# Residual seed of the FFN accumulator in a fused post-LN decoder layer (attention, mLSTM cross-attention, mixture of experts)

A Trainium2 kernel in Tile, reviewed for correctness before it was run.

## The reference

~~~python
import numpy as np
import jax
import jax.numpy as jnp
def _softmax(x, axis=-1):
    return jax.nn.softmax(x, axis=axis)
def _gelu(x):
    return jax.nn.gelu(x, approximate=True)
def _silu(x):
    return jax.nn.silu(x)
def _sigmoid(x):
    return jax.nn.sigmoid(x)
def _layernorm(x, axis=-1, eps=1e-05):
    m = jnp.mean(x, axis=axis, keepdims=True)
    v = jnp.var(x, axis=axis, keepdims=True)
    return (x - m) / jnp.sqrt(v + eps)
def _scatter_add(tgt, idx, src, axis=0):
    return tgt.at[idx].add(src)
def _segment_sum(src, seg, n):
    return jax.ops.segment_sum(src, seg, n)
kernel_name = 'mk_decoder_postln_d1_seqx_r8_5a9664'
def setup_inputs(seed: int=0):
    np.random.seed(seed)
    _w = jnp.asarray
    def _rec_inputs():
        import jax
        import jax.numpy as jnp
        _rk = jax.random.key(seed)
        x = -0.0002928 + 1 * jax.random.normal(jax.random.fold_in(_rk, 1), (64, 64, 128), jnp.float32)
        _lenS = 64 - jax.random.randint(jax.random.fold_in(_rk, 7), (64,), 0, max(1, 64 // 4) + 1, jnp.int32)
        _lenS2 = 64 - jax.random.randint(jax.random.fold_in(_rk, 8), (64,), 0, max(1, 64 // 4) + 1, jnp.int32)
        _ctx_1024P = jax.random.normal(jax.random.fold_in(_rk, 11), (64, 16, 128), jnp.float32)
        _ctx_1024c = jax.random.dirichlet(jax.random.fold_in(_rk, 511), 0.3 * jnp.ones((16,), jnp.float32), (64, 64))
        _ctx_1024t = jnp.einsum('bsk,bkd->bsd', _ctx_1024c, _ctx_1024P)
        _ctx_1024t = _ctx_1024t * jax.lax.rsqrt(jnp.mean(jnp.square(_ctx_1024t)) + 1e-12) * 0.953939
        ctx_1024 = -1.39393e-06 + 0.999914 * (_ctx_1024t + 0.3 * jax.random.normal(jax.random.fold_in(_rk, 611), (64, 64, 128), jnp.float32))
        return (x, ctx_1024)
    x, ctx_1024 = _rec_inputs()
    def _L0_attn_setup():
        import jax, jax.numpy as jnp
        import numpy as np
        DIM = 128
        HEADS = 8
        DIM_QK = 64
        MAX_POS = 10
        SCALE = DIM_QK ** (-0.5)
        key = jax.random.key(seed)
        ks = jax.random.split(key, 6)
        b, n = (4, 256)
        x = jax.random.normal(ks[0], (b, n, DIM), dtype=jnp.float32)
        mask = jnp.ones((b, n), dtype=bool)
        s = DIM ** (-0.5)
        W_qk = jax.random.normal(ks[1], (DIM, DIM_QK * HEADS * 2), dtype=jnp.float32) * s
        W_v = jax.random.normal(ks[2], (DIM, DIM), dtype=jnp.float32) * s
        W_out = jax.random.normal(ks[3], (DIM, DIM), dtype=jnp.float32) * s
        b_out = jnp.zeros((DIM,), dtype=jnp.float32)
        conv = jax.random.normal(ks[4], (HEADS, 2 * MAX_POS + 1), dtype=jnp.float32) * 0.02
        return {'x': x, 'mask': mask, 'W_qk': W_qk, 'W_v': W_v, 'W_out': W_out, 'b_out': b_out, 'conv': conv}
    _L0_attn_all = _L0_attn_setup()
    _L0_attn_in = {k: v for k, v in _L0_attn_all.items() if k in ('mask', 'W_qk', 'W_v', 'W_out', 'b_out', 'conv')}
    del _L0_attn_all
    def _L0_xattn_setup():
        import math
        import jax, jax.numpy as jnp
        import numpy as np
        B, S, H, NH = (2, 256, 128, 4)
        DH = H // NH
        def _mlstm_parallel(qh, kh, vh, ig, fg, eps=1e-06):
            b, nh, s, dh = qh.shape
            log_f = jax.nn.log_sigmoid(fg)
            pcs = jnp.pad(jnp.cumsum(log_f, axis=-1), ((0, 0), (0, 0), (1, 0)))
            mat = pcs[..., :, None] - pcs[..., None, :]
            ltr = jnp.tril(jnp.ones((s, s), dtype=bool))
            log_fg_matrix = jnp.where(ltr, mat[..., 1:, 1:], -jnp.inf)
            log_D = log_fg_matrix + ig[..., None, :]
            max_log_D = jnp.max(log_D, axis=-1, keepdims=True)
            D = jnp.exp(log_D - max_log_D)
            qk = jnp.einsum('bhsd,bhtd->bhst', qh, kh) / math.sqrt(dh)
            C = qk * D
            normalizer = jnp.maximum(jnp.abs(C.sum(axis=-1, keepdims=True)), jnp.exp(-max_log_D))
            Cn = C / (normalizer + eps)
            return jnp.einsum('bhst,bhtd->bhsd', Cn, vh)
        key = jax.random.key(seed)
        ks = jax.random.split(key, 8)
        gate_std = 1.0 / math.sqrt(3 * H)
        return {'q': jax.random.normal(ks[0], (B, S, H), jnp.float32), 'k': jax.random.normal(ks[1], (B, S, H), jnp.float32), 'v': jax.random.normal(ks[2], (B, S, H), jnp.float32), 'w_igate': jax.random.normal(ks[3], (NH, 3 * H), jnp.float32) * gate_std, 'b_igate': jax.random.normal(ks[4], (NH,), jnp.float32) * 0.1, 'w_fgate': jax.random.normal(ks[5], (NH, 3 * H), jnp.float32) * gate_std, 'b_fgate': jnp.linspace(3.4, 6.0, NH, dtype=jnp.float32), 'ln_weight': jnp.zeros((H,), jnp.float32)}
    _L0_xattn_all = _L0_xattn_setup()
    _L0_xattn_in = {k: v for k, v in _L0_xattn_all.items() if k in ('w_igate', 'b_igate', 'w_fgate', 'b_fgate', 'ln_weight')}
    del _L0_xattn_all
    def _L0_ffn_setup():
        import jax, jax.numpy as jnp
        import numpy as np
        H, F, E_SHARED, E_ROUTED, K = (128, 512, 1, 8, 2)
        def _expert(x, w_up, w_down):
            h = jax.nn.gelu(jnp.einsum('bsh,hf->bsf', x, w_up), approximate=False)
            return jnp.einsum('bsf,fh->bsh', h, w_down)
        key = jax.random.key(seed)
        ks = jax.random.split(key, 6)
        x = jax.random.normal(ks[0], (4, 256, H), dtype=jnp.float32)
        s = 0.02
        shared_up = jax.random.normal(ks[1], (E_SHARED, H, F), dtype=jnp.float32) * s
        shared_down = jax.random.normal(ks[2], (E_SHARED, F, H), dtype=jnp.float32) * s
        routed_up = jax.random.normal(ks[3], (E_ROUTED, H, F), dtype=jnp.float32) * s
        routed_down = jax.random.normal(ks[4], (E_ROUTED, F, H), dtype=jnp.float32) * s
        router_w = jax.random.normal(ks[5], (H, E_ROUTED), dtype=jnp.float32) * s
        return {'x': x, 'shared_up': shared_up, 'shared_down': shared_down, 'routed_up': routed_up, 'routed_down': routed_down, 'router_w': router_w}
    _L0_ffn_all = _L0_ffn_setup()
    _L0_ffn_in = {k: v for k, v in _L0_ffn_all.items() if k in ('shared_up', 'shared_down', 'routed_up', 'routed_down', 'router_w')}
    del _L0_ffn_all
    return {'x': x, 'ctx_1024': ctx_1024, 'L0_attn_mask': _L0_attn_in['mask'], 'L0_attn_W_qk': _L0_attn_in['W_qk'], 'L0_attn_W_v': _L0_attn_in['W_v'], 'L0_attn_W_out': _L0_attn_in['W_out'], 'L0_attn_b_out': _L0_attn_in['b_out'], 'L0_attn_conv': _L0_attn_in['conv'], 'L0_xattn_w_igate': _L0_xattn_in['w_igate'], 'L0_xattn_b_igate': _L0_xattn_in['b_igate'], 'L0_xattn_w_fgate': _L0_xattn_in['w_fgate'], 'L0_xattn_b_fgate': _L0_xattn_in['b_fgate'], 'L0_xattn_ln_weight': _L0_xattn_in['ln_weight'], 'L0_ffn_shared_up': _L0_ffn_in['shared_up'], 'L0_ffn_shared_down': _L0_ffn_in['shared_down'], 'L0_ffn_routed_up': _L0_ffn_in['routed_up'], 'L0_ffn_routed_down': _L0_ffn_in['routed_down'], 'L0_ffn_router_w': _L0_ffn_in['router_w']}
def reference(x, ctx_1024, L0_attn_mask, L0_attn_W_qk, L0_attn_W_v, L0_attn_W_out, L0_attn_b_out, L0_attn_conv, L0_xattn_w_igate, L0_xattn_b_igate, L0_xattn_w_fgate, L0_xattn_b_fgate, L0_xattn_ln_weight, L0_ffn_shared_up, L0_ffn_shared_down, L0_ffn_routed_up, L0_ffn_routed_down, L0_ffn_router_w):
    import jax
    import jax.numpy as jnp
    def _L0_attn_ref(x, mask, W_qk, W_v, W_out, b_out, conv):
        import jax, jax.numpy as jnp
        import numpy as np
        DIM = 128
        HEADS = 8
        DIM_QK = 64
        MAX_POS = 10
        SCALE = DIM_QK ** (-0.5)
        b, n, _ = x.shape
        h, dqk = (HEADS, DIM_QK)
        dv = DIM // h
        qk = x @ W_qk
        q, k = jnp.split(qk, 2, axis=-1)
        v = x @ W_v
        q = q.reshape(b, n, h, dqk).transpose(0, 2, 1, 3)
        k = k.reshape(b, n, h, dqk).transpose(0, 2, 1, 3)
        v = v.reshape(b, n, h, dv).transpose(0, 2, 1, 3)
        dots = jnp.einsum('bhid,bhjd->bhij', q, k) * SCALE
        seq = jnp.arange(n)
        dist = jnp.clip(seq[None, :] - seq[:, None], -MAX_POS, MAX_POS) + MAX_POS
        bias = conv[:, dist]
        attn = jax.nn.softmax(dots + bias[None], axis=-1)
        out = jnp.einsum('bhij,bhjd->bhid', attn, v)
        out = out.transpose(0, 2, 1, 3).reshape(b, n, h * dv)
        return out @ W_out + b_out
    def _L0_xattn_ref(q, k, v, w_igate, b_igate, w_fgate, b_fgate, ln_weight):
        import math
        import jax, jax.numpy as jnp
        import numpy as np
        B, S, H, NH = (2, 256, 128, 4)
        DH = H // NH
        def _mlstm_parallel(qh, kh, vh, ig, fg, eps=1e-06):
            b, nh, s, dh = qh.shape
            log_f = jax.nn.log_sigmoid(fg)
            pcs = jnp.pad(jnp.cumsum(log_f, axis=-1), ((0, 0), (0, 0), (1, 0)))
            mat = pcs[..., :, None] - pcs[..., None, :]
            ltr = jnp.tril(jnp.ones((s, s), dtype=bool))
            log_fg_matrix = jnp.where(ltr, mat[..., 1:, 1:], -jnp.inf)
            log_D = log_fg_matrix + ig[..., None, :]
            max_log_D = jnp.max(log_D, axis=-1, keepdims=True)
            D = jnp.exp(log_D - max_log_D)
            qk = jnp.einsum('bhsd,bhtd->bhst', qh, kh) / math.sqrt(dh)
            C = qk * D
            normalizer = jnp.maximum(jnp.abs(C.sum(axis=-1, keepdims=True)), jnp.exp(-max_log_D))
            Cn = C / (normalizer + eps)
            return jnp.einsum('bhst,bhtd->bhsd', Cn, vh)
        b, s, h = q.shape
        nh = b_igate.shape[0]
        dh = h // nh
        gin = jnp.concatenate([q, k, v], axis=-1)
        ig = jnp.einsum('bsd,hd->bhs', gin, w_igate) + b_igate[None, :, None]
        fg = jnp.einsum('bsd,hd->bhs', gin, w_fgate) + b_fgate[None, :, None]
        qh = q.reshape(b, s, nh, dh).transpose(0, 2, 1, 3)
        kh = k.reshape(b, s, nh, dh).transpose(0, 2, 1, 3)
        vh = v.reshape(b, s, nh, dh).transpose(0, 2, 1, 3)
        hst = _mlstm_parallel(qh, kh, vh, ig, fg)
        mean = hst.mean(axis=-1, keepdims=True)
        var = hst.var(axis=-1, keepdims=True)
        hn = (hst - mean) / jnp.sqrt(var + 1e-05)
        scale = (1.0 + ln_weight).reshape(nh, dh)
        hn = hn * scale[None, :, None, :]
        return hn.transpose(0, 2, 1, 3).reshape(b, s, h)
    def _L0_ffn_ref(x, shared_up, shared_down, routed_up, routed_down, router_w):
        import jax, jax.numpy as jnp
        import numpy as np
        H, F, E_SHARED, E_ROUTED, K = (128, 512, 1, 8, 2)
        def _expert(x, w_up, w_down):
            h = jax.nn.gelu(jnp.einsum('bsh,hf->bsf', x, w_up), approximate=False)
            return jnp.einsum('bsf,fh->bsh', h, w_down)
        shared_out = jnp.zeros_like(x)
        for i in range(E_SHARED):
            shared_out = shared_out + _expert(x, shared_up[i], shared_down[i])
        probs = jax.nn.softmax(jnp.einsum('bsh,he->bse', x, router_w), axis=-1)
        top_k_prob, top_k_idx = jax.lax.top_k(probs, K)
        onehot = jax.nn.one_hot(top_k_idx, E_ROUTED, dtype=x.dtype)
        gates = jnp.einsum('bsk,bske->bse', top_k_prob, onehot)
        routed_out = jnp.zeros_like(x)
        for e in range(E_ROUTED):
            y = _expert(x, routed_up[e], routed_down[e])
            routed_out = routed_out + gates[..., e:e + 1] * y
        return shared_out + routed_out + x
    x = _layernorm(x + _L0_attn_ref(x, L0_attn_mask, L0_attn_W_qk, L0_attn_W_v, L0_attn_W_out, L0_attn_b_out, L0_attn_conv), axis=-1)
    x = _layernorm(x + _L0_xattn_ref(x, ctx_1024, ctx_1024, L0_xattn_w_igate, L0_xattn_b_igate, L0_xattn_w_fgate, L0_xattn_b_fgate, L0_xattn_ln_weight), axis=-1)
    x = _layernorm(x + _L0_ffn_ref(x, L0_ffn_shared_up, L0_ffn_shared_down, L0_ffn_routed_up, L0_ffn_routed_down, L0_ffn_router_w), axis=-1)
    return x
_drawn_inputs = setup_inputs
def setup_inputs(seed=0):
    import zlib
    import numpy as np
    out = dict(_drawn_inputs(seed))
    spreads = {'L0_attn_b_out': (0.0, 0.1), 'L0_xattn_ln_weight': (0.0, 0.1)}
    factors = {'L0_attn_conv': 8.0,
     'L0_xattn_b_igate': 58.737,
     'L0_ffn_routed_up': 8.0,
     'L0_ffn_routed_down': 8.0,
     'L0_ffn_router_w': 8.0,
     'L0_ffn_shared_up': 3.49,
     'L0_ffn_shared_down': 3.404}
    for name, (base, spread) in spreads.items():
        noise = np.random.default_rng([zlib.crc32(name.encode()), seed]).standard_normal(out[name].shape)
        drawn = base * np.exp(spread * noise) if base else spread * noise
        out[name] = jnp.asarray(drawn.astype(out[name].dtype))
    for name, factor in factors.items():
        out[name] = (out[name] * factor).astype(out[name].dtype)
    return out
~~~

## The kernel before

This version gave wrong values:

~~~text
output 0 (64, 64, 128): relative error 2.821e-01 (under 2e-2 is asked for); farthest at (14, 52, 33): 2.6497609615325928 for 1.1663944721221924
~~~

~~~python
import math
from contextlib import ExitStack
import concourse.bass as bass
import concourse.tile as tile
from concourse import mybir
from concourse.masks import make_identity
from concourse._compat import with_exitstack
F32 = mybir.dt.float32
AF = mybir.ActivationFunctionType
ALU = mybir.AluOpType
AX = mybir.AxisListType
PSUM = bass.MemoryType.PSUM
DRAM = bass.MemoryType.DRAM
NEG = -1e30
RESET = -3.0e38
@with_exitstack
def kernel_body(
    ctx: ExitStack,
    tc: tile.TileContext,
    x: bass.AP,
    cx: bass.AP,
    W_qk: bass.AP,
    W_v: bass.AP,
    W_out: bass.AP,
    b_out: bass.AP,
    conv: bass.AP,
    w_ig: bass.AP,
    b_ig: bass.AP,
    w_fg: bass.AP,
    b_fg: bass.AP,
    ln_w: bass.AP,
    sh_up: bass.AP,
    sh_down: bass.AP,
    r_up: bass.AP,
    r_down: bass.AP,
    router: bass.AP,
    out: bass.AP,
):
    nc = tc.nc
    B, S, D = x.shape
    H = conv.shape[0]
    HP = H // 2
    DV = D // H
    MAXP = (conv.shape[1] - 1) // 2
    NH = w_ig.shape[0]
    DH = D // NH
    E = r_up.shape[0]
    F = r_up.shape[2]
    FC = F // 128
    NTOK = B * S
    NT = NTOK // 128
    CT = 4
    NCH = NT // CT
    CTOK = CT * 128
    CB = CTOK // S
    QSCALE = (W_qk.shape[1] // (2 * H)) ** -0.5
    XSCALE = 1.0 / math.sqrt(DH)
    EPS = 1e-5
    const = ctx.enter_context(tc.tile_pool(name="const", bufs=1))
    ps2 = ctx.enter_context(tc.tile_pool(name="ps2", bufs=2, space=PSUM))
    ps1 = ctx.enter_context(tc.tile_pool(name="ps1", bufs=4, space=PSUM))
    def bank(name):
        return ps1.tile([128, 512], F32, tag="ps1", name=name)
    nc.scalar.preload_act_table_set("natural_log_exp_and_others")
    xf = x.flatten_outer_dims().rearrange("(n p) d -> p n d", p=128)
    cf = cx.flatten_outer_dims().rearrange("(n p) d -> p n d", p=128)
    of = out.flatten_outer_dims().rearrange("(n p) d -> p n d", p=128)
    ident = const.tile([128, 128], F32, name="ident")
    make_identity(nc, ident)
    wqk = const.tile([128, W_qk.shape[1]], F32, name="wqk")
    wv = const.tile([128, 2, HP, DV], F32, name="wv")
    wout = const.tile([128, D], F32, name="wout")
    rw = const.tile([128, E], F32, name="rw")
    bo = const.tile([128, D], F32, name="bo")
    lnw = const.tile([128, D], F32, name="lnw")
    bi = const.tile([NH, 1], F32, name="bi")
    bf = const.tile([32 + NH, 1], F32, name="bf")
    up = const.tile([128, E + 1, F], F32, name="up")
    down = const.tile([128, E + 1, FC, D], F32, name="down")
    cmask = const.tile([128, S], F32, name="cmask")
    nc.gpsimd.memset(cmask, 0.0)
    for half in range(2):
        m = cmask[half * 64 : half * 64 + 64, :]
        nc.gpsimd.affine_select(
            out=m, in_=m, pattern=[[1, S]], compare_op=ALU.is_ge, fill=NEG, base=0, channel_multiplier=-1
        )
    keep = const.tile([NH, CTOK], F32, name="keep")
    nc.gpsimd.memset(keep, 1.0)
    nc.gpsimd.memset(keep.rearrange("p (b s) -> p b s", s=S)[:, :, 0:1], 0.0)
    restart = const.tile([NH, CTOK], F32, name="restart")
    nc.gpsimd.memset(restart, 0.0)
    nc.gpsimd.memset(restart.rearrange("p (b s) -> p b s", s=S)[:, :, 0:1], RESET)
    rank = const.tile([128, E], F32, name="rank")
    for e in range(E):
        nc.gpsimd.memset(rank[:, e : e + 1], float(E - e))
    mhalf = const.tile([128, CT * NH], F32, name="mhalf")
    nc.gpsimd.memset(mhalf, -0.5)
    nc.scalar.dma_start(out=wqk, in_=W_qk)
    nc.scalar.dma_start(out=wout, in_=W_out)
    nc.scalar.dma_start(out=rw, in_=router)
    nc.scalar.dma_start(out=bo, in_=b_out.partition_broadcast(128))
    nc.scalar.dma_start(out=lnw, in_=ln_w.partition_broadcast(128))
    nc.scalar.dma_start(out=bi, in_=b_ig.unsqueeze(1))
    nc.scalar.dma_start(out=bf[32 : 32 + NH, :], in_=b_fg.unsqueeze(1))
    nc.vector.tensor_scalar(lnw, lnw, 1.0, None, ALU.add)
    biasE = const.tile([128, 2, HP, S], F32, name="biasE")
    wgx = const.tile([128, 32 + NH], F32, name="wgx")
    wgc = const.tile([128, 32 + NH], F32, name="wgc")
    with tc.tile_pool(name="setup", bufs=1) as sp, tc.tile_pool(name="scratch", bufs=1, space=DRAM) as dp:
        NE = 2 * S - 1
        cv = sp.tile([H, 2 * MAXP + 1], F32, name="cv")
        nc.sync.dma_start(out=cv, in_=conv)
        ext = sp.tile([H, NE], F32, name="ext")
        lo, hi = S - 1 - MAXP, S + MAXP
        nc.vector.tensor_copy(ext[:, lo:hi], cv)
        nc.vector.tensor_copy(ext[:, 0:lo], cv[:, 0:1].to_broadcast([H, lo]))
        nc.vector.tensor_copy(ext[:, hi:NE], cv[:, 2 * MAXP : 2 * MAXP + 1].to_broadcast([H, NE - hi]))
        extd = dp.tile([H, NE], F32, name="extd")
        nc.sync.dma_start(out=extd, in_=ext)
        ed = extd[:, :]
        biasR = sp.tile([S, H, S], F32, name="biasR")
        nc.sync.dma_start(out=biasR, in_=bass.AP(ed.tensor, ed.offset, [[1, S], [NE, H], [1, S]]))
        flip = sp.tile([S, 2, S], F32, name="flip")
        nc.gpsimd.memset(flip, 0.0)
        nc.gpsimd.affine_select(
            out=flip, in_=flip, pattern=[[0, 2], [1, S]], compare_op=ALU.not_equal, fill=1.0,
            base=-(S - 1), channel_multiplier=1,
        )
        pb = bank("pb")
        nc.tensor.matmul(
            pb, lhsT=flip.rearrange("p a b -> p (a b)"),
            rhs=biasR.rearrange("p (hp par) j -> p par hp j", par=2), start=True, stop=True,
        )
        nc.vector.tensor_copy(biasE.rearrange("p a h j -> p (a h j)"), pb)
        wvr = sp.tile([128, D], F32, name="wvr")
        nc.sync.dma_start(out=wvr, in_=W_v)
        nc.vector.tensor_copy(wv, wvr.rearrange("p (hp par d) -> p par hp d", par=2, d=DV))
        wg = sp.tile([32 + NH, 3, D], F32, name="wg")
        nc.gpsimd.memset(wg, 0.0)
        nc.sync.dma_start(out=wg[0:NH], in_=w_ig.rearrange("h (t d) -> h t d", t=3))
        nc.sync.dma_start(out=wg[32 : 32 + NH], in_=w_fg.rearrange("h (t d) -> h t d", t=3))
        pw = bank("pw").rearrange("p (t w) -> p t w", t=4)
        for t in range(3):
            nc.tensor.transpose(pw[:, t, : 32 + NH], wg[:, t, :], ident[: 32 + NH, : 32 + NH])
        nc.vector.tensor_copy(wgx, pw[:, 0, : 32 + NH])
        nc.vector.tensor_copy(wgc, pw[:, 1, : 32 + NH])
        nc.vector.tensor_tensor(wgc, pw[:, 2, : 32 + NH], wgc, ALU.add)
    x2 = const.tile([128, NT, D], F32, name="x2")
    x2T = const.tile([128, NTOK], F32, name="x2T")
    gates = const.tile([128, NT, E], F32, name="gates")
    def layernorm(pool, src, dst):
        st = pool.tile([128, CT, 6], F32, tag="ln_st", name="ln_st")
        mv = pool.tile([128, CT, 2], F32, tag="ln_mv", name="ln_mv")
        rs = pool.tile([128, CT], F32, tag="ln_rs", name="ln_rs")
        for t in range(CT):
            nc.vector.bn_stats(st[:, t, :], src[:, t, :])
        for t in range(CT):
            nc.vector.bn_aggr(mv[:, t, :], st[:, t, :])
        nc.gpsimd.tensor_scalar(rs, mv[:, :, 1], EPS, None, ALU.add)
        nc.gpsimd.tensor_tensor(rs, rs, mhalf[:, :CT], ALU.pow)
        for t in range(CT):
            nc.vector.tensor_scalar(
                dst[:, t, :], src[:, t, :], mv[:, t, 0:1], rs[:, t : t + 1], ALU.subtract, ALU.mult
            )
    with ExitStack() as ph:
        zero = ph.enter_context(tc.tile_pool(name="zero", bufs=1))
        io = ph.enter_context(tc.tile_pool(name="io", bufs=2))
        one = ph.enter_context(tc.tile_pool(name="one", bufs=1))
        two = ph.enter_context(tc.tile_pool(name="two", bufs=2))
        vbds, vzs, xbds, m5s, a5s = [], [], [], [], []
        for i in range(2):
            vbd = zero.tile([128, CB, HP, 2, DV], F32, name=f"vbd{i}")
            nc.gpsimd.memset(vbd, 0.0)
            vbds.append(vbd)
            vz = zero.tile([128, CT, 2, NH, DH + 1], F32, name=f"vz{i}")
            nc.gpsimd.memset(vz, 0.0)
            for b2 in range(2):
                nc.gpsimd.memset(vz[b2 * 64 : b2 * 64 + 64, :, b2, :, DH : DH + 1], 1.0)
            vzs.append(vz)
            xbd = zero.tile([128, CB // 2, NH, S], F32, name=f"xbd{i}")
            nc.gpsimd.memset(xbd, 0.0)
            xbds.append(xbd)
            m5 = zero.tile([NH + 1, CB // 2, NH, S], F32, name=f"m5{i}")
            nc.gpsimd.memset(m5, 0.0)
            nc.gpsimd.affine_select(
                out=m5, in_=m5, pattern=[[0, CB // 2], [1, NH], [0, S]], compare_op=ALU.not_equal,
                fill=1.0, base=0, channel_multiplier=-1,
            )
            m5s.append(m5)
            a5 = zero.tile([NH + 1, CTOK], F32, name=f"a5{i}")
            nc.gpsimd.memset(a5, 1.0)
            a5s.append(a5)
        def chunk(c):
            t0 = c * CT
            xc = io.tile([128, CT, D], F32, tag="xc", name="xc")
            cc = io.tile([128, CT, D], F32, tag="cc", name="cc")
            nc.sync.dma_start(out=xc, in_=xf[:, t0 : t0 + CT, :])
            nc.sync.dma_start(out=cc, in_=cf[:, t0 : t0 + CT, :])
            vbd, vz, a5 = vbds[c % 2], vzs[c % 2], a5s[c % 2]
            def transposed(src, name):
                p = bank(f"p_{name}")
                for t in range(CT):
                    nc.tensor.transpose(p[:, t * 128 : t * 128 + 128], src[:, t, :], ident)
                return p
            xT = two.tile([128, CTOK], F32, tag="xT", name="xT")
            nc.scalar.copy(xT, transposed(xc, "xT"))
            cT = two.tile([128, CTOK], F32, tag="cT", name="cT")
            nc.scalar.copy(cT, transposed(cc, "cT"))
            for b2 in range(2):
                r = slice(b2 * 64, b2 * 64 + 64)
                nc.gpsimd.tensor_copy(
                    vz[r, :, b2, :, 0:DH], cc[r, :, :].rearrange("p t (h d) -> p t h d", h=NH)
                )
            nc.gpsimd.tensor_tensor(xc, xc, bo.unsqueeze(1).to_broadcast([128, CT, D]), ALU.add)
            qT = one.tile([128, HP, CTOK], F32, tag="qT", name="qT")
            kT = one.tile([128, HP, CTOK], F32, tag="kT", name="kT")
            for hp in range(HP):
                for which, dst in ((0, qT), (1, kT)):
                    p = bank("p_qk")
                    col = (which * HP + hp) * 128
                    nc.tensor.matmul(p, lhsT=wqk[:, col : col + 128], rhs=xT, start=True, stop=True)
                    if which == 0:
                        nc.scalar.mul(dst[:, hp, :], p, QSCALE)
                    else:
                        nc.vector.tensor_copy(dst[:, hp, :], p)
            pv = bank("p_v").rearrange("p (b w) -> p b w", b=CB)
            for b in range(CB):
                for par in range(2):
                    nc.tensor.matmul(
                        pv[par * 64 : par * 64 + 64, b, :], lhsT=xT[:, b * S : b * S + S],
                        rhs=wv[:, par].rearrange("p h d -> p (h d)"), start=True, stop=True,
                    )
            for par in range(2):
                r = slice(par * 64, par * 64 + 64)
                nc.scalar.copy(
                    vbd[r, :, :, par, :].rearrange("p b h d -> p (b h) d"),
                    pv[r].rearrange("p b (h d) -> p (b h) d", d=DV),
                )
            po = bank("p_o").rearrange("p (t d) -> p t d", t=CT)
            for hf in range(2):
                sc = ps2.tile([128, 2, 2, HP, S], F32, tag="ps2", name="sc")
                for t in range(2):
                    for b2 in range(2):
                        col = ((hf * 2 + t) * 2 + b2) * S
                        for hp in range(HP):
                            for par in range(2):
                                r = slice(par * 64, par * 64 + 64)
                                nc.tensor.matmul(
                                    sc[b2 * 64 : b2 * 64 + 64, par, t, hp, :],
                                    lhsT=qT[r, hp, col : col + S], rhs=kT[r, hp, col : col + S],
                                    start=True, stop=True,
                                )
                a = two.tile([128, 2, HP, 2, S], F32, tag="a", name="a")
                for t in range(2):
                    nc.vector.tensor_tensor(
                        a[:, t].rearrange("p h r j -> p r h j"), sc[:, :, t], biasE, ALU.add
                    )
                a3 = a.rearrange("p t h r j -> p (t h r) j")
                n3 = [128, 2 * H, S]
                mx = two.tile([128, 2 * H], F32, tag="mx", name="mx")
                nc.vector.tensor_reduce(mx, a3, AX.X, ALU.max)
                nc.gpsimd.tensor_tensor(a3, a3, mx.unsqueeze(2).to_broadcast(n3), ALU.subtract)
                nc.scalar.activation(a3, a3, AF.Exp)
                sm = two.tile([128, 2 * H], F32, tag="sm", name="sm")
                nc.vector.tensor_reduce(sm, a3, AX.X, ALU.add)
                nc.vector.reciprocal(sm, sm)
                nc.vector.tensor_tensor(a3, a3, sm.unsqueeze(2).to_broadcast(n3), ALU.mult)
                pov = bank("p_ov")
                for t in range(2):
                    pt = bank("p_at")
                    for hp in range(HP):
                        nc.tensor.transpose(
                            pt[:, hp * 128 : hp * 128 + 128], a[:, t, hp].rearrange("p r j -> p (r j)"), ident
                        )
                    aT = two.tile([128, HP, 2, S], F32, tag="aT", name="aT")
                    nc.scalar.copy(aT.rearrange("p h b i -> p (h b i)"), pt)
                    for b2 in range(2):
                        b = (hf * 2 + t) * 2 + b2
                        for hp in range(HP):
                            nc.tensor.matmul(
                                pov[hp * 32 : hp * 32 + 32, (t * 2 + b2) * S : (t * 2 + b2) * S + S],
                                lhsT=vbd[:, b, hp].rearrange("p r d -> p (r d)"), rhs=aT[:, hp, b2, :],
                                start=True, stop=True,
                            )
                oT = two.tile([128, 256], F32, tag="oT", name="oT")
                nc.scalar.copy(oT, pov[:, :256])
                for t in range(2):
                    nc.tensor.matmul(
                        po[:, hf * 2 + t, :], lhsT=oT[:, t * 128 : t * 128 + 128], rhs=wout,
                        start=True, stop=True,
                    )
            nc.vector.tensor_tensor(xc, po, xc, ALU.add)
            x1 = two.tile([128, CT, D], F32, tag="x1", name="x1")
            layernorm(two, xc, x1)
            p1 = transposed(x1, "x1T")
            x1T = two.tile([128, CTOK], F32, tag="x1T", name="x1T")
            nc.scalar.copy(x1T, p1)
            pg = bank("p_g")
            nc.tensor.matmul(pg[: 32 + NH, :], lhsT=wgx, rhs=x1T, start=True, stop=False)
            nc.tensor.matmul(pg[: 32 + NH, :], lhsT=wgc, rhs=cT, start=False, stop=True)
            z = one.tile([NH, CTOK], F32, tag="z", name="z")
            nc.vector.tensor_scalar(z, pg[32 : 32 + NH, :], bf[32 : 32 + NH, :], None, ALU.add)
            l = one.tile([NH, CTOK], F32, tag="l", name="l")
            nc.scalar.activation(l, z, AF.Abs)
            nc.scalar.activation(l, l, AF.Exp, scale=-1.0)
            nc.scalar.activation(l, l, AF.Ln, bias=1.0)
            nc.vector.scalar_tensor_tensor(z, z, 0.0, l, ALU.min, ALU.subtract)
            fc = one.tile([NH, CTOK], F32, tag="fc", name="fc")
            nc.vector.tensor_tensor_scan(fc, keep, z, 0.0, ALU.mult, ALU.add)
            nc.vector.scalar_tensor_tensor(a5[0:NH, :], pg[0:NH, :], bi, fc, ALU.add, ALU.subtract)
            mr = one.tile([NH, CTOK], F32, tag="mr", name="mr")
            nc.vector.tensor_tensor_scan(mr, restart, a5[0:NH, :], 0.0, ALU.add, ALU.max)
            nc.gpsimd.tensor_tensor(fc, fc, mr, ALU.add)
            nc.gpsimd.tensor_scalar(mr, mr, -1.0, None, ALU.mult)
            pm = bank("p_m")
            for t in range(CT):
                nc.tensor.transpose(
                    pm[:, t * NH : t * NH + NH], fc[:, t * 128 : t * 128 + 128], ident[:NH, :NH]
                )
            em = two.tile([128, CT * NH], F32, tag="em", name="em")
            nc.scalar.activation(em, pm[:, : CT * NH], AF.Exp, scale=-1.0)
            nm = two.tile([128, CT, NH], F32, tag="nm", name="nm")
            hs = one.tile([128, CT, NH, DH], F32, tag="hs", name="hs")
            for hf in range(2):
                xbd, m5 = xbds[hf], m5s[hf]
                for h in range(NH):
                    r = slice(h * DH, h * DH + DH)
                    src = x1T[r, hf * 256 : hf * 256 + 256].rearrange("p (b s) -> p b s", s=S)
                    nc.gpsimd.tensor_copy(xbd[r, :, h, :], src)
                    nc.sync.dma_start(
                        out=m5[NH : NH + 1, :, h, :],
                        in_=mr[h : h + 1, hf * 256 : hf * 256 + 256].rearrange("p (b s) -> p b s", s=S),
                    )
                pl = bank("p_l").rearrange("p (t w) -> p t w", t=2)
                pq = bank("p_q").rearrange("p (t w) -> p t w", t=2)
                for t in range(2):
                    for b2 in range(2):
                        bh = t * 2 + b2
                        col = (hf * 4 + bh) * S
                        r = slice(b2 * 64, b2 * 64 + 64)
                        nc.tensor.matmul(
                            pl[r, t, :], lhsT=a5[:, col : col + S],
                            rhs=m5[:, bh].rearrange("p h s -> p (h s)"), start=True, stop=True,
                        )
                        nc.tensor.matmul(
                            pq[r, t, :], lhsT=cT[:, col : col + S],
                            rhs=xbd[:, bh].rearrange("p h s -> p (h s)"), start=True, stop=True,
                        )
                dd = two.tile([128, 2, NH * S], F32, tag="dd", name="dd")
                d3 = dd.rearrange("p t (h s) -> p (t h) s", s=S)
                nc.vector.tensor_tensor(
                    d3, pl.rearrange("p t (h s) -> p (t h) s", s=S),
                    cmask.unsqueeze(1).to_broadcast([128, 2 * NH, S]), ALU.add,
                )
                nc.scalar.activation(dd, dd, AF.Exp)
                nc.vector.scalar_tensor_tensor(dd, pq, XSCALE, dd, ALU.mult, ALU.mult)
                ph_ = bank("p_h")[:, : 2 * NH * (DH + 1)].rearrange("p (t h d) -> p t h d", t=2, h=NH)
                for t in range(2):
                    for h in range(NH):
                        for b2 in range(2):
                            nc.tensor.matmul(
                                ph_[b2 * 64 : b2 * 64 + 64, t, h, :], lhsT=dd[:, t, h * S : h * S + S],
                                rhs=vz[:, hf * 2 + t, b2, h, :], start=True, stop=True,
                            )
                nh_ = nm[:, hf * 2 : hf * 2 + 2, :].rearrange("p t h -> p (t h)")
                p3 = ph_.rearrange("p t h d -> p (t h) d")
                nc.scalar.activation(nh_.unsqueeze(2), p3[:, :, DH : DH + 1], AF.Abs)
                nc.vector.tensor_tensor(nh_, nh_, em[:, hf * 2 * NH : (hf + 1) * 2 * NH], ALU.max)
                nc.vector.tensor_scalar(nh_, nh_, 1e-6, None, ALU.add)
                nc.vector.reciprocal(nh_, nh_)
                nc.vector.tensor_tensor(
                    hs[:, hf * 2 : hf * 2 + 2].rearrange("p t h d -> p (t h) d"), p3[:, :, 0:DH],
                    nh_.unsqueeze(2).to_broadcast([128, 2 * NH, DH]), ALU.mult,
                )
            g3 = hs.rearrange("p t h d -> p (t h) d")
            n3 = [128, CT * NH, DH]
            mu = two.tile([128, CT * NH], F32, tag="mu", name="mu")
            nc.vector.tensor_reduce(mu, g3, AX.X, ALU.add)
            nc.gpsimd.tensor_scalar(mu, mu, 1.0 / DH, None, ALU.mult)
            nc.gpsimd.tensor_tensor(g3, g3, mu.unsqueeze(2).to_broadcast(n3), ALU.subtract)
            sq = one.tile([128, CT * NH, DH], F32, tag="sq", name="sq")
            nc.scalar.activation(sq, g3, AF.Square)
            va = two.tile([128, CT * NH], F32, tag="va", name="va")
            nc.vector.tensor_reduce(va, sq, AX.X, ALU.add)
            nc.gpsimd.tensor_scalar(va, va, 1.0 / DH, EPS, ALU.mult, ALU.add)
            nc.gpsimd.tensor_tensor(va, va, mhalf, ALU.pow)
            nc.vector.tensor_tensor(g3, g3, va.unsqueeze(2).to_broadcast(n3), ALU.mult)
            hw = hs.rearrange("p t h d -> p t (h d)")
            nc.gpsimd.tensor_tensor(hw, hw, lnw.unsqueeze(1).to_broadcast([128, CT, D]), ALU.mult)
            nc.vector.tensor_tensor(x1, x1, hw, ALU.add)
            xs = x2[:, t0 : t0 + CT, :]
            layernorm(two, x1, xs)
            tk = slice(c * CTOK, (c + 1) * CTOK)
            nc.scalar.copy(x2T[:, tk], transposed(xs, "x2T"))
            pr = bank("p_r")
            for t in range(CT):
                col = c * CTOK + t * 128
                nc.tensor.matmul(
                    pr[:, t * E : t * E + E], lhsT=x2T[:, col : col + 128], rhs=rw, start=True, stop=True
                )
            n3 = [128, CT, E]
            p3 = pr[:, : CT * E].rearrange("p (t e) -> p t e", e=E)
            pp = two.tile(n3, F32, tag="pp", name="pp")
            p2 = two.tile(n3, F32, tag="p2", name="p2")
            w = two.tile(n3, F32, tag="w", name="w")
            o1 = two.tile(n3, F32, tag="o1", name="o1")
            v = two.tile([128, CT], F32, tag="v", name="v")
            vb = v.unsqueeze(2).to_broadcast(n3)
            rb = rank.unsqueeze(1).to_broadcast(n3)
            nc.vector.tensor_reduce(v, p3, AX.X, ALU.max)
            nc.vector.tensor_tensor(pp, p3, vb, ALU.subtract)
            nc.scalar.activation(pp, pp, AF.Exp)
            nc.vector.tensor_reduce(v, pp, AX.X, ALU.add)
            nc.vector.reciprocal(v, v)
            nc.vector.tensor_tensor(pp, pp, vb, ALU.mult)
            def largest(src, dst):
                nc.vector.tensor_reduce(v, src, AX.X, ALU.max)
                nc.vector.tensor_tensor(w, src, vb, ALU.is_equal)
                nc.vector.tensor_tensor(w, w, rb, ALU.mult)
                nc.vector.tensor_reduce(v, w, AX.X, ALU.max)
                nc.vector.tensor_tensor(dst, w, vb, ALU.is_equal)
            largest(pp, o1)
            nc.vector.scalar_tensor_tensor(p2, o1, -2.0, pp, ALU.mult, ALU.add)
            largest(p2, w)
            nc.vector.tensor_tensor(w, w, o1, ALU.add)
            nc.vector.tensor_tensor(gates[:, t0 : t0 + CT, :], pp, w, ALU.mult)
        for c in range(NCH):
            chunk(c)
            if c == 0:
                for e in range(E + 1):
                    u, d = (sh_up[0], sh_down[0]) if e == 0 else (r_up[e - 1], r_down[e - 1])
                    nc.sync.dma_start(out=up[:, e, :], in_=u)
                    nc.sync.dma_start(out=down[:, e], in_=d.rearrange("(fc p) d -> p fc d", p=128))
    with tc.tile_pool(name="ffn", bufs=3) as fp:
        def first(c, e):
            hT = fp.tile([128, FC, CTOK], F32, tag="hT", name="hT")
            for f2 in range(FC // 2):
                p = ps2.tile([128, 2, CTOK], F32, tag="ps2", name="p_up")
                for k in range(2):
                    f0 = (f2 * 2 + k) * 128
                    nc.tensor.matmul(
                        p[:, k, :], lhsT=up[:, e, f0 : f0 + 128], rhs=x2T[:, c * CTOK : (c + 1) * CTOK],
                        start=True, stop=True,
                    )
                nc.scalar.activation(hT[:, f2 * 2 : f2 * 2 + 2, :], p, AF.Gelu)
            return hT
        def second(c, e, hT, acc):
            p = bank("p_dn").rearrange("p (t d) -> p t d", t=CT)
            for t in range(CT):
                for f in range(FC):
                    nc.tensor.matmul(
                        p[:, t, :], lhsT=hT[:, f, t * 128 : t * 128 + 128], rhs=down[:, e, f, :],
                        start=(f == 0), stop=(f == FC - 1),
                    )
            if e == 0:
                nc.vector.tensor_tensor(acc, p, x2[:, c * CT : (c + 1) * CT, :], ALU.add)
                return
            for t in range(CT):
                g = gates[:, c * CT + t, e - 1 : e]
                nc.vector.scalar_tensor_tensor(acc[:, t, :], p[:, t, :], g, acc[:, t, :], ALU.mult, ALU.add)
            if e == E:
                y = fp.tile([128, CT, D], F32, tag="y", name="y")
                layernorm(fp, acc, y)
                nc.sync.dma_start(out=of[:, c * CT : (c + 1) * CT, :], in_=y)
        pending = None
        acc = None
        for c in range(NCH):
            for e in range(E + 1):
                hT = first(c, e)
                if pending is not None:
                    second(*pending)
                if e == 0:
                    acc = fp.tile([128, CT, D], F32, tag="acc", name="acc")
                pending = (c, e, hT, acc)
        second(*pending)
_INS = [
    "x", "ctx_1024", "L0_attn_W_qk", "L0_attn_W_v", "L0_attn_W_out", "L0_attn_b_out", "L0_attn_conv",
    "L0_xattn_w_igate", "L0_xattn_b_igate", "L0_xattn_w_fgate", "L0_xattn_b_fgate", "L0_xattn_ln_weight",
    "L0_ffn_shared_up", "L0_ffn_shared_down", "L0_ffn_routed_up", "L0_ffn_routed_down", "L0_ffn_router_w",
]
_OUTS = [((64, 64, 128), "float32")]
def kernel(**inputs):
    import numpy as _np
    import concourse.bacc as _bacc
    import concourse.tile as _tile
    from concourse import mybir as _mybir
    from concourse.bass_utils import run_bass_kernel_spmd as _run
    nc = _bacc.Bacc("TRN2", target_bir_lowering=False, num_devices=1)
    arrays, args = {}, []
    for name in _INS:
        a = _np.ascontiguousarray(inputs[name])
        arrays[f"in_{name}_dram"] = a
        args.append(nc.dram_tensor(f"in_{name}_dram", a.shape, _mybir.dt.from_np(a.dtype), kind="ExternalInput").ap())
    for i, (shape, dtype) in enumerate(_OUTS):
        dt = _mybir.dt.from_np(_np.dtype(dtype))
        args.append(nc.dram_tensor(f"out_{i}_dram", shape, dt, kind="ExternalOutput").ap())
    with _tile.TileContext(nc) as tc:
        kernel_body(tc, *args)
    r = _run(nc, [arrays], core_ids=[0])
    got = tuple(r.results[0][f"out_{i}_dram"] for i in range(len(_OUTS)))
    return got[0]
~~~

## The change

The FFN reference already returns its own input added to the shared and routed outputs, and the layer adds that input again before the last layernorm. The accumulator for each 512-token chunk is therefore seeded with the shared expert's result plus twice the second-layernorm output. One fused VectorE instruction reads the shared expert's product from PSUM and the scaled residual from SBUF. The routed experts are then added with their gates, as before.

~~~diff
--- before.py
+++ after.py
@@ -452,9 +452,9 @@
                         p[:, t, :], lhsT=hT[:, f, t * 128 : t * 128 + 128], rhs=down[:, e, f, :],
                         start=(f == 0), stop=(f == FC - 1),
                     )
             if e == 0:
-                nc.vector.tensor_tensor(acc, p, x2[:, c * CT : (c + 1) * CT, :], ALU.add)
+                nc.vector.scalar_tensor_tensor(acc, x2[:, c * CT : (c + 1) * CT, :], 2.0, p, ALU.mult, ALU.add)
                 return
             for t in range(CT):
                 g = gates[:, c * CT + t, e - 1 : e]
                 nc.vector.scalar_tensor_tensor(acc[:, t, :], p[:, t, :], g, acc[:, t, :], ALU.mult, ALU.add)
~~~

## The check

The check is the build for the chip, then a run in the instruction-level simulator with its race detector on. The run must end, and the outputs must be finite and agree with the reference within bounds. The ways it can end:

A. it passes
B. a data race: two accesses to the same memory (SBUF, PSUM or DRAM) that nothing orders, a PSUM bank conflict among them
C. a semaphore race: a wait that different increments can meet, or an increment or clear that is not ordered with a wait and can change what the wait sees
D. deadlock or hang: instructions wait on each other for ever, whether the build finds the cycle, the simulator stops, or the run times out
E. NaN or inf turns up in an output or on the way
F. wrong values: finite, but they differ from the reference by more than the check allows
G. a read of memory that was never written or still holds another tile's data, or an access out of bounds
H. the build refuses the kernel: no space, an operand or instruction that the hardware rules do not allow, or a check of the builder such as low-precision accumulation
I. the chip stops the program with an error

## The review, before the run

**The changed line.** The reference computes `_layernorm(x + _L0_ffn_ref(x, ...))`, and `_L0_ffn_ref` ends in `return shared_out + routed_out + x`. The argument of the last layernorm is therefore 2·x2 + shared + routed. The old seed was `p + x2`, one residual short. The new seed is (x2 · 2.0) + p. The operand order (out, in0, scalar, in1, op0, op1) matches other uses, such as `scalar_tensor_tensor(p2, o1, -2.0, pp, ALU.mult, ALU.add)`.

**Operands.** `acc`, the `x2` slice and `p` are all [128, 4, 128] fp32. Only `p` is in PSUM, so the limit of one PSUM tensor input per VectorE instruction, stated in the Trainium skill's PSUM page, is kept. All operands start at partition 0. The instruction reads and writes the same tiles as the one it replaces, so Tile derives the same orderings and slot releases.

**Does the missing residual explain the whole old error?**
- Shared branch: pre-activation std is about 0.79 and output std about 0.74.
- Routed branch: pre-activation std is about 1.81 and one expert's output std about 4.4. Top-2 gates with squares summing to about 0.39 give variance near 7.5.
- With noise variance n² ≈ 8, the cosine between 2x+n and x+n is 10/√(12·9) ≈ 0.962. That gives a relative error of about 0.275, against the reported 0.282.
- A large second fault is unlikely, but one of a few percent could hide, so the rest needs checking.

**Attention.**
- `biasR[p,h,j]` is ext[h, p+j], and `flip` selects p = 63−i, giving j−i+63. The conv values fill 53..73 and the ends are clamped. This is correct.
- Head order hp·2+par agrees in `wqk`, `wv`, `vbd`, `pov` rows and `wout`.
- `QSCALE` is 64^-0.5 and is applied to q only. `b_out` is added to `xc` after its transpose is traced, so the projections see the raw x.

**mLSTM.**
- `z` and `l` form log-sigmoid as min(z,0) − ln(1+exp(−|z|)).
- `keep` zeroes the carried sum at each batch start. `restart` at −3.0e38 plus a modest state stays finite.
- `a5` is ig − fc. Row 4 holds ones against −mr in `m5`, so `pl` is a5[t] − mr[s], the reference's log_D − max.
- `cmask` keeps s ≥ t in each 64-partition half. A wrong channel base would wipe out odd batches and push the old error far above 0.28.
- The ones column of `vz` gives the normaliser sum. The order abs, max with `em`, +1e-6, reciprocal matches the reference. `ln_weight` is applied as 1+w.

**Router.** The rank trick breaks ties toward the lower index, as `top_k` does. Gates are unrenormalised probabilities, as in the reference.

**FFN accumulation.** Each `t` group in `p_dn` finishes its four `f` steps before the next starts. A later `start` clearing the bank's written bits therefore harms no open group. `up[:, 0]` and `down[:, 0]` hold the shared expert, and `gates[..., e-1]` matches the routed index. AF.Gelu corresponds to `approximate=False`.

**Accumulator life.** `pending` carries the old `acc` through `first(c, 0)` of the next chunk, and its last use is traced before that chunk allocates its own. With `bufs=3`, the seed at e == 0 precedes the eight gated additions and the layernorm at `e == E`. The seed runs once per chunk, so the doubled residual is not repeated per expert.

**Races, hangs, memory.** No manual semaphores or new tiles appear. The previous version built, ran to its end and gave finite values with the same buffers and waits.

**Least trust.** The place is a small numeric discrepancy hidden beneath the old 0.28, in Gelu evaluation or a near-tie in the top-2. Either should stay well below 2e-2.

Chances: A 0.93, B 0.01, C 0.003, D 0.005, E 0.004, F 0.04, G 0.003, H 0.004, I 0.001.

Forecast: A

## The result

The version passed the check.

## Why

The two versions differ in one line of code, which issues one instruction per chunk. With `nc.vector.tensor_tensor(acc, p, x2[...], ALU.add)` the result was `relative error 2.821e-01 (under 2e-2 is asked for)`; with the new seed the check passes. So the missing residual accounts for all of the excess error. Everything left unchanged is good enough to stay inside the bound.

**Why two residuals.** The reference has two additions of the same tensor. `_L0_ffn_ref` ends in `return shared_out + routed_out + x`, and the caller takes `_layernorm(x + _L0_ffn_ref(x, ...))`. The layernorm input is 2·x2 + shared + routed. The last layernorm removes overall scale, so one lost residual does not show up as a size error. It changes the mix between residual and expert output. With expert variance near 8 against unit residual variance, the cosine is 10/√(12·9) ≈ 0.962 and the relative error about 0.275, close to the reported 0.282.

**Operand order.** `scalar_tensor_tensor(acc, x2[...], 2.0, p, ALU.mult, ALU.add)` applies the scalar to the first tensor. Had `p` and `x2` been swapped, the result would be 2·p + x2. The shared expert would be doubled, the residual would still be single, and no tool check on shapes would object (not run).

**Where it sits.** The seed is inside `if e == 0:` and returns at once, so each chunk gets it once. The next eight calls use `acc[:, t, :]` as the added operand. Had the extra residual been put in the gated path, it would have entered eight times (not run).

**Ordering.** `p` is written by 16 matmuls, four `t` groups of four `f` steps, each group closed before the next opens. The VectorE instruction reads `p` through the tile, so Tile makes it wait for the writer. It also holds the bank's slot until the read is done. `x2` is written in the earlier phase by `layernorm(two, x1, xs)` and only read here. `acc` is first written by this seed, and `layernorm(fp, acc, y)` is traced only after the last gated addition of that chunk. With `bufs=3`, the next chunk's `acc` does not need the old slot at once.

**Operand rules.** Only `p` is in PSUM; `x2` and `acc` are in SBUF. All three are fp32, shaped [128, 4, 128] and start at partition 0. The limit of one PSUM tensor input for VectorE, stated in the Trainium skill's page on PSUM, is kept.

**What the pass also closes.** The mask built per 64-partition half, the log-domain mLSTM gates and `AF.Gelu` against `approximate=False` stay within the bound on these inputs in the simulator. Nothing printed shows that the router met a tie, so the rank tie-break rests on reading the code.

**Not settled.** The passing version's relative error is not printed, so its margin below 2e-2 is unknown. A small discrepancy in the experts' Gelu or in a near-tied top-2 choice may still be present within the bound. The variance estimate is hand arithmetic, not a measurement.

## On a chip

The Trainium skill's page on activation LUTs says ScalarE results come from table splines that are not fp32-exact, with exp measured off by up to 165 ULP. Whether the GpSimd `ALU.pow` behind `layernorm` gives the same values on silicon rests on nothing shown. No run on a chip is shown.

## The review in hindsight

The forecast was right. The deciding step was reading the end of `_L0_ffn_ref` together with its call site and finding x added twice. The review then asked whether that one term could explain the whole reported error. The estimate of 0.275 against 0.282 made a second large fault unlikely, and the pass bears that out.

The statement `AF.Gelu corresponds to approximate=False` held as far as the pass shows, but it was given without a supporting line. The estimate could not have excluded a gap of a percent or two there; only the pass shows that it stays within the bound. The review did name Gelu evaluation among the places of least trust, which fits.

## What to carry to other kernels

When a block's reference function already adds its input, check whether the caller adds it again, and count the residual terms at the input of the next normalisation. A normalisation afterwards can hide a missing residual as a moderate change of mix rather than an obvious scale error. When an earlier run printed an error figure, estimate what the proposed cause alone would produce; agreement makes a second large fault less likely, but does not exclude another fault. For a fused scale-and-add, check which operand the scalar multiplies and that the seed runs once per accumulator.
